# A change to a kernel

A Trainium2 kernel in raw Bass. Each change is traced through the code before it is run; then its result is given, and at the end why.

## The inputs

The reference program's inputs, by name, type and shape:

~~~text
x: float32 [3125, 128]
src: int32 [53125]
dst: int32 [53125]
edge_attr_128: float32 [53125, 128]
edge_type_3: int32 [53125]
edge_weight: float32 [53125]
L0_gnn_W1: float32 [128, 32]
L0_gnn_b1: float32 [32]
L0_gnn_W2: float32 [32, 64]
L0_gnn_b2: float32 [64]
L0_gnn_W3: float32 [64, 128]
L0_gnn_b3: float32 [128]
L1_gnn_w1: float32 [128, 128]
L1_gnn_w2: float32 [128, 128]
L1_gnn_w3: float32 [128, 128]
L1_gnn_w4: float32 [128, 128]
L1_gnn_w5: float32 [128, 128]
L1_gnn_w6: float32 [128, 128]
L1_gnn_mlp_w1: float32 [128, 256]
L1_gnn_mlp_b1: float32 [256]
L1_gnn_mlp_w2: float32 [256, 128]
L1_gnn_mlp_b2: float32 [128]
L1_gnn_gamma: float32 [128]
L1_gnn_beta: float32 [128]
L2_gnn_W: float32 [128, 128]
L2_gnn_b: float32 [128]
L2_gnn_a1: float32 [1]
L2_gnn_gamma: float32 [128]
L2_gnn_beta: float32 [128]
L2_gnn_a2: float32 [1]
L3_gnn_weight: float32 [3, 128, 128]
~~~

## The kernel

This version passes the check below. Parts that the changes do not touch are left out, as marked.

~~~python
import concourse.bass as bass
from concourse import mybir
from contextlib import ExitStack
FP32 = mybir.dt.float32
BF16 = mybir.dt.bfloat16
I32 = mybir.dt.int32
ALU = mybir.AluOpType
ACT = mybir.ActivationFunctionType
AX = mybir.AxisListType
P = 125
GRP = 5
CUT = 3
PARTS = ((0, CUT), (CUT, GRP))
# ... lines 14 to 17 left out
def build(nc, t, out, last_layer=4):
    N, D = t["x"].shape
    E = t["src"].shape[0]
    NT = N // P
    ET = E // P
    GR = ET // GRP
    GE = GRP * P
    BL = E // P
    LB = ET // GRP
# ... lines 27 to 33 left out
    with ctx:
        def sb(name, shape, dt=FP32):
            return ctx.enter_context(nc.sbuf_tensor(name, shape, dt))
        def dram(name, shape, dt=FP32):
            return nc.dram_tensor(name, shape, dt, kind="Internal").ap()
        sems = {}
        def sem(name):
            if name not in sems:
                sems[name] = ctx.enter_context(nc.semaphore(name))
            return sems[name]
        keep_d = dram("keep_d", (E,), BF16)
        reset_d = dram("reset_d", (E + 1,), BF16)
        deg_d = dram("deg_d", (E, 1))
        table = [dram("table1", (N, D1)), dram("table2", (N, D1)), dram("table3", (N, D2)), None,
# ... lines 48 to 59 stand in the diff
        last_edge = sb("last_edge", [P, NT], I32)
        block_row = sb("block_row", [P, NT], I32)
        occupied = sb("occupied", [P, NT])
# ... lines 63 to 69 left out
        w_e3 = sb("w_e3", [D, D])
        w_e5 = sb("w_e5", [D, D])
# ... lines 72 to 81 left out
        own = sb("own", [P, NT, D])
# ... lines 83 to 85 left out
        small = sb("small", [128, 8, NT])
        tmp2n = tmp2[0:P, :].rearrange("p (i d) -> p i d", d=D)
        def ends(d):
            return arena[:, 0:NT * d].rearrange("p (i d) -> p i d", d=d)
        rows = sb("rows", [P, GRP, D])
# ... lines 91 to 97 stand in the diff
        run_m = sb("run_m", [D, 1 + GE])
        logit = sb("logit", [D, GE])
        fall = sb("fall", [D, GE])
        alpha = sb("alpha", [D, GE])
        beta = sb("beta", [D, GE])
        betax = sb("betax", [D, GE])
        eT = sb("eT", [D, GE])
        uT = sb("uT", [D, GE])
        rows_out = sb("rows_out", [P, GRP * 2 * D])
        PS = ctx.enter_context(nc.psum_tensor("PS", [128, 8 * BANK], FP32))
        def bank(b, p, n, at=0):
            return PS[0:p, b * BANK + at:b * BANK + at + n]
        def tiles(dr, p=P):
            return dr.rearrange("(i p) d -> p i d", p=p)
        ctx.enter_context(nc.allow_non_contiguous_dma(reason="index lists and columns of weights, once"))
        block = ctx.enter_context(nc.Block())
        GCN = {0: (D1, table[0], srcT), 1: (D1, table[1], srcT), 2: (D2, table[2], srcT),
               4: (D, table[4], srcT), 5: (D, table[5], relT)}
        ORDER = {0: 0, 1: 1, 2: 2, 4: 3, 5: 4}
        @block.gpsimd
# ... lines 118 to 123 stand in the diff
            nc.gpsimd.iota(block_row[:, :], [[P, NT]], base=0, channel_multiplier=1).then_inc(sem("node_numbers"), 1)
            eng.wait_ge(sem("ident_cleared"), 1)
            nc.gpsimd.affine_select(out=ident[:, :], in_=ident[:, :], compare_op=ALU.not_equal, fill=1.0,
                                    base=0, pattern=[[-1, 128]], channel_multiplier=1).then_inc(sem("const_ready"), 1)
            eng.wait_ge(sem("block_row_ready"), 1)
            dst_blocks = t["dst"].rearrange("(b l) -> b l", l=BL)
            arena_i = arena[:, :].bitcast(I32)
            for i in range(NT):
                eng.indirect_dma_start(out=arena_i[:, i * BL:(i + 1) * BL], out_offset=None, in_=dst_blocks,
                                       in_offset=bass.IndirectOffsetOnAxis(ap=block_row[:, i:i + 1], axis=0)
                                       ).then_inc(sem("block_landed"), 16)
            eng.wait_ge(sem("last_edge_ready"), 1)
            eng.wait_ge(sem("deg_stored"), 16)
            for i in range(NT):
                eng.indirect_dma_start(out=small[0:P, 0, i:i + 1], out_offset=None, in_=deg_d,
                                       in_offset=bass.IndirectOffsetOnAxis(ap=last_edge[:, i:i + 1], axis=0)
                                       ).then_inc(sem("deg_landed"), 16)
            def gather(dst_ap, tab, index):
                return eng.indirect_dma_start(out=dst_ap, out_offset=None, in_=tab,
                                              in_offset=bass.IndirectOffsetOnAxis(ap=index, axis=0))
            def gather_pass(k):
                d, tab, index = GCN[k]
                base = ORDER[k] * GR
                staged = ORDER[k] * (GR + 1) * GRP
                eng.wait_ge(sem(f"table_stored{k}"), 16)
                for b in range(GRP):
                    eng.wait_ge(sem("idx_staged"), staged + b + 1)
                    if base:
                        eng.wait_ge(sem("rows_turned"), (base - 1) * GRP + (b + 1))
                    gather(rows[:, b, 0:d], tab, idx[:, b:b + 1]).then_inc(sem(f"rows_landed{b}"), 16)
                with nc.gpsimd.Fori(1, GR, 1) as g:
                    for b in range(GRP):
                        eng.wait_ge(sem("idx_staged"), g * GRP + (staged + b + 1))
                        nc.gpsimd.nop(nofuse=True)
                        eng.wait_ge(sem("rows_turned"), (g + (base - 1)) * GRP + (b + 1))
                        nc.gpsimd.nop(nofuse=True)
                        gather(rows[:, b, 0:d], tab, idx[:, b:b + 1]).then_inc(sem(f"rows_landed{b}"), 16)
            def fetch_ends(k):
                w = WIDTH[k]
                eng.wait_ge(sem(f"sums_stored{k}"), 1)
# ... lines 164 to 181 stand in the diff
                    for part in range(2):
                        part_gathers(g, part, False)
            for k in range(3):
# ... lines 185 to 193 left out
        def _(eng):
            arrive = sem("edge_lists_landed")
            for n, name in enumerate(("src", "dst", "edge_type_3", "edge_weight")):
# ... lines 197 to 199 left out
                eng.dma_start(view.rearrange("r (j p) -> r j p", j=GRP),
                              t[name].rearrange("(j r p) -> r j p", j=GRP, p=P)).then_inc(arrive, 16)
            blk = sem("blocks_landed")
            own_i = own[:, :, :].rearrange("p i d -> p (i d)").bitcast(I32)
            eng.dma_start(own_i[:, 0:BL], t["dst"].rearrange("(p l) -> p l", l=BL)).then_inc(blk, 16)
            eng.dma_start(own_i[1:P, BL:BL + 1], t["dst"].rearrange("(p l) -> p l", l=BL)[0:P - 1, BL - 1:BL]).then_inc(blk, 16)
            eng.dma_start(own_i[0:1, BL:BL + 1], t["dst"].rearrange("(a n) -> a n", a=1)[:, 0:1]).then_inc(blk, 16)
            eng.dma_start(own[:, :, :].rearrange("p i d -> p (i d)")[:, 2 * BL:3 * BL],
                          t["edge_weight"].rearrange("(p l) -> p l", l=BL)).then_inc(blk, 16)
            own_r = own_i[0:1, 3 * BL:3 * BL + 3 * P].rearrange("a (c p) -> a c p", c=3)
# ... lines 210 to 215 stand in the diff
                loads.append((att_w[:, c, :], t["L1_gnn_" + n]))
            loads += [(w_e3[:, :], t["L1_gnn_w3"]), (w_e5[:, :], t["L1_gnn_w5"]), (mlp1[:, :], t["L1_gnn_mlp_w1"]),
# ... lines 218 to 228 left out
            for dst_ap, src_ap in loads:
                eng.dma_start(dst_ap, src_ap).then_inc(wl, 16)
# ... lines 231 to 233 left out
            eng.dma_start(reset_v[:, 0:E].rearrange("a (p l) -> (a p) l", l=BL), reset_blocks(own)).then_inc(sem("keep_stored"), 16)
            eng.dma_start(reset_v[:, E:E + 1], reset_blocks(own)[0:1, 0:1]).then_inc(sem("keep_stored"), 16)
# ... lines 236 to 238 left out
            eng.wait_ge(sem("carry_row_ready"), 1)
            eng.dma_start(small[0:P, 1, 0:1], carry_row(own)).then_inc(sem("carry_landed"), 16)
# ... lines 241 to 246 stand in the diff
                    src_ap = reset_v[:, bass.ds(g * GE + (a * P + 1), (b - a) * P)]
# ... lines 248 to 283 stand in the diff
            for k, w in ((0, D1), (1, D1), (2, D2)):
# ... lines 285 to 294 stand in the diff
            if last_layer >= 4:
                tab = table[5].rearrange("(r i p) d -> p i r d", p=P, r=NREL)
# ... lines 297 to 302 left out
                eng.sem_inc(sem("table_stored5"), 16)
                stream(5)
            eng.wait_ge(sem("out_ready"), 1)
            eng.dma_start(tiles(out), x[:, :, :]).then_inc(sem("out_stored"), 16)
            eng.wait_ge(sem("out_stored"), 16)
        @block.tensor
        def _(pe):
            count = {"groups": 0, "turned": 0}
            pe.wait_ge(sem("const_ready"), 1)
            for n in range(4):
                pe.wait_ge(sem("lists_float"), n + 1)
                for j in range(GRP):
                    ins = nc.tensor.transpose(bank(n, P, LB, j * LB), list_f(tmp, tmp2, n)[0:LB, j * P:(j + 1) * P], ident[0:LB, 0:LB])
                ins.then_inc(sem("lists_turned"), 1)
            pe.wait_ge(sem("block_rows_float"), 1)
            nc.tensor.matmul(bank(4, P, P), ones[0:1, 0:P], small_row(x6), start=True, stop=True).then_inc(sem("block_first_spread"), 1)
            def to_channels(src, d, ready, value=1):
                pe.wait_ge(sem(ready), value)
                for a in range(0, NT, 4):
# ... lines 322 to 324 left out
                    for i in range(a, min(a + 4, NT)):
                        ins = nc.tensor.transpose(bank(n % 2, d, P, (i - a) * P), src[:, i, 0:d], ident[0:P, 0:P])
# ... lines 327 to 329 left out
            def node_product(w, width, k, per_bank):
                for j, a in enumerate(range(0, NT, per_bank)):
# ... lines 332 to 335 left out
                    for i in range(a, min(a + per_bank, NT)):
                        ins = nc.tensor.matmul(bank(2 + n % 6, P, width, (i - a) * width), xT[0:k, i * P:(i + 1) * P],
                                               w, start=True, stop=True)
                    ins.then_inc(sem("products_ready"), 1)
                    count["groups"] += 1
            def gcn_pass(k):
                d = WIDTH[k]
                base = ORDER[k] * GR
                def forward(g, part, first):
                    a, b = PARTS[part]
                    if not first:
                        pe.wait_ge(sem("scanned"), (g + (base - 1)) * 2 + (part + 1))
                    for i in range(a, b):
                        pe.wait_ge(sem("rows_weighted"), (g + base) * GRP + (i + 1))
                        if d < 128:
                            nc.tensor.nop(nofuse=True)
                        nc.tensor.transpose(bank(part, d, P, (i - a) * P), rows[:, i, 0:d], ident[0:P, 0:P]
                                            ).then_inc(sem("rows_turned"), 1)
                def back(g, part):
                    a, b = PARTS[part]
                    pe.wait_ge(sem("scanned"), (g + base) * 2 + (part + 1))
                    if d < 128:
                        nc.tensor.nop(nofuse=True)
                    for i in range(a, b):
                        ins = nc.tensor.transpose(bank(2 + part, P, d, (i - a) * d), run_s[0:d, i * P:(i + 1) * P], ident[0:d, 0:d])
                    ins.then_inc(sem("sums_turned"), 1)
                forward(0, 0, base == 0)
                forward(0, 1, base == 0)
                with nc.tensor.Fori(0, GR - 1, 1) as g:
                    for part in range(2):
                        pe.wait_ge(sem("rows_out_filled"), (g + base) * 2 + (part + 1))
                        back(g, part)
                        forward(g + 1, part, False)
                for part in range(2):
# ... lines 370 to 378 stand in the diff
                    for i in range(a, b):
                        ins = nc.tensor.transpose(bank(0, D, P, (i - a) * P), e_rows[:, i, :], ident[0:P, 0:P])
                    ins.then_inc(sem("e_turned"), 1)
# ... lines 382 to 401 stand in the diff
                    pe.wait_ge(sem("att_scanned"), g * 2 + (part + 1))
                    pe.wait_ge(sem("att_rows_out_filled"), g * 2 + (part + 1))
                    for i in range(a, b):
# ... lines 405 to 416 stand in the diff
            pe.wait_ge(sem("lists_copied"), 4)
            pe.wait_ge(sem("weights_landed"), 16 * WEIGHT_LOADS)
# ... lines 419 to 427 left out
            to_channels(tmp, D2, "conv3_input")
            node_product(w3[:, :], D, D2, BANK // D)
# ... lines 430 to 436 stand in the diff
                hid = 0
                for a in range(0, NT, 4):
# ... lines 439 to 441 left out
                    for h in range(HD // 128):
                        ins = nc.tensor.matmul(bank(h, 128, m), mlp1[:, h * 128:(h + 1) * 128], xT[:, a * P:a * P + m],
                                               start=True, stop=True)
                        ins.then_inc(sem("hidden_ready"), 1)
# ... lines 446 to 449 left out
                    for i in range(a, min(a + 4, NT)):
                        for h in range(HD // 128):
                            ins = nc.tensor.matmul(bank(2 + n % 6, P, D, (i - a) * D), hidden(eT, uT, h)[:, (i - a) * P:(i - a + 1) * P],
                                                   mlp2[:, h, :], start=(h == 0), stop=(h == HD // 128 - 1))
                    ins.then_inc(sem("products_ready"), 1)
                    count["groups"] += 1
            if last_layer >= 3:
# ... lines 457 to 468 left out
                for a in range(0, NT, 4):
                    n = count["groups"]
                    pe.wait_ge(sem("products_taken"), n - 5)
                    for i in range(a, min(a + 4, NT)):
                        ins = nc.tensor.transpose(bank(2 + n % 6, P, D, (i - a) * D), tmp2[:, i * P:(i + 1) * P], ident[:, :])
# ... lines 474 to 481 left out
        def _(act):
            count = {"turned": 0, "groups": 0, "steps": 0}
            def done(ins):
                count["steps"] += 1
                ins.then_inc(sem("scalar_steps"), 1)
                act.wait_ge(sem("scalar_steps"), count["steps"])
            def copy_channels(d):
                for a in range(0, NT, 4):
# ... lines 490 to 492 left out
                    nc.scalar.activation(xT[0:d, a * P:a * P + m], bank(n % 2, d, m), ACT.Copy).then_inc(sem("channels_copied"), 1)
                    count["turned"] += 1
            def gcn_pass(k):
                d = WIDTH[k]
                base = ORDER[k] * GR
                def weigh(g, part):
                    a, b = PARTS[part]
                    for i in range(a, b):
                        act.wait_ge(sem(f"rows_landed{i}"), (g + (base + 1)) * 16)
                        nc.scalar.activation(rows[:, i, 0:d], rows[:, i, 0:d], ACT.Copy,
                                             scale=weightT[:, bass.ds(g * GRP + i, 1)]).then_inc(sem("rows_weighted"), 1)
                def empty(g, part):
                    a, b = PARTS[part]
                    act.wait_ge(sem("sums_turned"), (g + base) * 2 + (part + 1))
                    nc.scalar.activation(rows_out[:, a * d:b * d], bank(2 + part, P, (b - a) * d), ACT.Copy
# ... lines 508 to 514 stand in the diff
                    act.wait_ge(sem("rows_out_free"), g + (base + 1))
                    for part in range(2):
                        empty(g, part)
                        weigh(g + 1, part)
                act.wait_ge(sem("rows_out_free"), GR + base)
                for part in range(2):
                    empty(GR - 1, part)
            def attention_pass():
                def forward(g, part):
                    a, b = PARTS[part]
                    n = (b - a) * P
                    cols = slice(a * P, b * P)
                    act.wait_ge(sem("e_turned"), g * 2 + (part + 1))
                    nc.scalar.activation(eT[:, cols], bank(0, D, n), ACT.Copy).then_inc(sem("att_e_copied"), 1)
                    act.wait_ge(sem("att_u_turned"), g * 2 + (part + 1))
                    nc.scalar.activation(uT[:, cols], bank(1, D, n), ACT.Copy).then_inc(sem("att_u_copied"), 1)
                def exps(g, part):
                    a, b = PARTS[part]
                    cols = slice(a * P, b * P)
                    c = g * 2 + part
                    act.wait_ge(sem("att_falls_made"), c + 1)
                    nc.scalar.activation(beta[:, cols], fall[:, cols], ACT.Relu)
                    nc.scalar.activation(alpha[:, cols], fall[:, cols], ACT.Relu, scale=-1.0).then_inc(sem("att_clipped"), 1)
# ... lines 538 to 569 stand in the diff
                act.wait_ge(sem("norm_variance"), n + 1)
                nc.scalar.activation(small[0:P, 3, :], small[0:P, 2, :], ACT.Sqrt).then_inc(sem("norm_roots"), 1)
            copy_channels(D)
            act.wait_ge(sem("deg_clamped"), 1)
            nc.scalar.activation(small[0:P, 3, :], small[0:P, 2, :], ACT.Sqrt).then_inc(sem("deg_roots"), 1)
            gcn_pass(0)
            act.wait_ge(sem("elu_input"), 1)
            nc.scalar.activation(tmp2n[:, :, 0:D1], tmp2n[:, :, 0:D1], ACT.Exp).then_inc(sem("elu_exp"), 1)
# ... lines 578 to 580 left out
            nc.scalar.activation(tmp2n[:, :, 0:D2], tmp2n[:, :, 0:D2], ACT.Exp).then_inc(sem("elu_exp"), 1)
# ... lines 582 to 584 left out
            if last_layer >= 2:
                copy_channels(D)
                for i in range(NT):
# ... lines 588 to 593 left out
                    nc.scalar.activation(x6[:, i, :], bank(b, P, D, 3 * D), ACT.Copy).then_inc(sem("products_taken"), 1)
# ... lines 595 to 620 left out
        def _(dve):
            V = nc.vector
            count = {"steps": 0, "groups": 0, "norms": 0}
            def done(ins):
                count["steps"] += 1
                ins.then_inc(sem("vector_steps"), 1)
                dve.wait_ge(sem("vector_steps"), count["steps"])
                return ins
# ... lines 629 to 632 left out
            for n in range(2):
                V.tensor_copy(list_f(tmp, tmp2, n)[0:LB, :], lists_i[:, n * GE:(n + 1) * GE]).then_inc(sem("lists_float"), 1)
            dve.wait_ge(sem("lists_float"), 1)
            V.scalar_tensor_tensor(list_f(tmp, tmp2, 2)[0:LB, :], lists_i[:, 2 * GE:3 * GE], float(N), list_f(tmp, tmp2, 0)[0:LB, :],
                                   ALU.mult, ALU.add).then_inc(sem("lists_float"), 1)
            V.tensor_copy(list_f(tmp, tmp2, 3)[0:LB, :], tmp2[0:LB, 3 * GE:4 * GE]).then_inc(sem("lists_float"), 1)
# ... lines 639 to 648 left out
            dve.sem_inc(sem("keep_ready"), 1)
            rr = own_i[0:1, 3 * BL:3 * BL + 3 * P].rearrange("a (c p) -> a c p", c=3)
            done(V.tensor_copy(small_row(x6), rr[:, 0, :]))
            dve.sem_inc(sem("block_rows_float"), 1)
            sumw = run_w(own)
            done(V.memset(own_f[:, 5 * BL:5 * BL + 1], 0.0))
            done(V.tensor_tensor_scan(sumw, keep_f, own_f[:, 2 * BL:3 * BL], 0.0, ALU.mult, ALU.add))
# ... lines 656 to 662 stand in the diff
            cmp = x6[:, :, 0:P]
            xfirst = small_bc(x6)
            bc_first = bank(4, P, P)
            done(V.tensor_tensor(cmp_buf(arena), bc_first[:, None, :].to_broadcast([P, NT, P]),
                                 node_id[:, :, None].to_broadcast([P, NT, P]), ALU.is_le))
            done(V.tensor_reduce(small[0:P, 4, :], cmp_buf(arena), AX.X, ALU.add))
            done(V.tensor_scalar(small[0:P, 4, :], small[0:P, 4, :], -1.0, 0.0, ALU.add, ALU.max))
            done(V.tensor_copy(block_row[:, :], small[0:P, 4, :]))
            dve.sem_inc(sem("block_row_ready"), 1)
# ... lines 672 to 682 left out
            dve.sem_inc(sem("carry_row_ready"), 1)
# ... lines 684 to 688 left out
            dve.sem_inc(sem("degree_ready"), 1)
            dve.wait_ge(sem("block_landed"), 16 * NT)
            arena_i = arena[:, :].bitcast(I32)
            junk = tmp2[0:P, 0:BL]
            for i in range(NT):
                done(V.tensor_scalar(junk, arena_i[:, i * BL:(i + 1) * BL], node_id[:, i:i + 1], 0.0, ALU.is_le, ALU.add,
                                     accum_out=small[0:P, 5, i:i + 1]))
                done(V.tensor_scalar(junk, arena_i[:, i * BL:(i + 1) * BL], node_id[:, i:i + 1], 0.0, ALU.is_equal, ALU.add,
# ... lines 697 to 702 stand in the diff
            dve.wait_ge(sem("deg_landed"), 16 * NT)
            done(V.tensor_tensor(small[0:P, 0, :], small[0:P, 0, :], occupied[:, :], ALU.mult))
            done(V.tensor_scalar(small[0:P, 0, :], small[0:P, 0, :], 1.0, None, ALU.add))
            done(V.tensor_scalar(small[0:P, 2, :], small[0:P, 0, :], 1e-30, None, ALU.max))
            dve.sem_inc(sem("deg_clamped"), 1)
# ... lines 708 to 724 left out
            def gcn_pass(k):
                d = WIDTH[k]
                base = ORDER[k] * GR
                kbase = k * GR
                def stage(g, b):
                    V.tensor_copy(idx[:, b:b + 1], GCN[k][2][:, bass.ds(g * GRP + b, 1)]).then_inc(sem("idx_staged"), 1)
                def scan(g, part):
# ... lines 732 to 738 left out
                    V.tensor_tensor_scan(run_s[0:d, a * P:b * P], keep[0:d, a * P:b * P], bank(part, d, (b - a) * P),
                                         before, ALU.mult, ALU.add).then_inc(sem("scanned"), 1)
# ... lines 741 to 743 left out
                dve.wait_ge(sem("scanned"), base * 2 + 1)
                scan(0, 1)
                with V.Fori(1, GR, 1) as g:
                    for part in range(2):
                        dve.wait_ge(sem("scanned"), (g + base) * 2 + part)
                        dve.wait_ge(sem("sums_turned"), (g + (base - 1)) * 2 + (part + 1))
# ... lines 750 to 753 left out
            def elu(dst_ap, src_ap, w, n):
                done(V.tensor_scalar(tmp2n[:, :, 0:w], src_ap, 0.0, None, ALU.min))
                dve.sem_inc(sem("elu_input"), 1)
# ... lines 757 to 759 left out
            def layer_norm(dst_ap, src_ap):
# ... lines 761 to 764 left out
                dve.sem_inc(sem("norm_centred"), 1)
                dve.wait_ge(sem("norm_squares"), n + 1)
                done(V.tensor_reduce(small[0:P, 2, :], tmp2n, AX.X, ALU.add))
                done(V.tensor_scalar(small[0:P, 2, :], small[0:P, 2, :], 1.0 / D, EPS, ALU.mult, ALU.add))
                dve.sem_inc(sem("norm_variance"), 1)
                dve.wait_ge(sem("norm_roots"), n + 1)
# ... lines 771 to 782 stand in the diff
                if k == 0:
                    done(V.tensor_tensor(tmp[:, :, 0:w], tmp[:, :, 0:w], chan(row_of["L0_gnn_b1"], NT, w), ALU.add))
                    elu(tmp[:, :, 0:w], tmp[:, :, 0:w], w, 1)
                    done(V.tensor_tensor(own[:, :, 0:w], tmp[:, :, 0:w], each(dinv, w), ALU.mult))
                    dve.sem_inc(sem("table_ready1"), 1)
                elif k == 1:
                    dve.sem_inc(sem("conv2_input"), 1)
# ... lines 790 to 794 left out
                    dve.sem_inc(sem("table_ready2"), 1)
                else:
                    dve.sem_inc(sem("conv3_input"), 1)
# ... lines 798 to 801 left out
                    dve.sem_inc(sem("x_new"), 1)
            def attention_pass():
                def first_half(g, part, first):
# ... lines 805 to 808 left out
                    dve.wait_ge(sem("att_edges_mixed"), c + 1)
                    dve.wait_ge(sem("att_u_copied"), c + 1)
                    V.tensor_tensor(logit[:, cols], bank(2 + part, D, n), uT[:, cols], ALU.mult
                                    ).then_inc(sem("att_logits_made"), 1)
                    if part == 0 and not first:
                        V.tensor_copy(run_m[:, 0:1], run_m[:, GE:GE + 1]).then_inc(sem("att_max_carried"), 1)
                        dve.wait_ge(sem("att_max_carried"), g)
                    dve.wait_ge(sem(f"keep_landed{part}"), (g + (3 * GR + 1)) * 16)
                    dve.wait_ge(sem("att_logits_made"), c + 1)
                    V.tensor_tensor_scan(run_m[:, 1 + a * P:1 + b * P], logit[:, cols], keep[:, cols],
                                         run_m[:, a * P:a * P + 1], ALU.max, ALU.add).then_inc(sem("att_max_scanned"), 1)
                    dve.wait_ge(sem("att_max_scanned"), c + 1)
# ... lines 821 to 824 left out
                def second_half(g, part, first):
# ... lines 826 to 835 left out
                    at = a * P - 1 if part else GE - 1
                    V.tensor_tensor_scan(run_s[:, cols], alpha[:, cols], beta[:, cols], run_s[:, at:at + 1],
                                         ALU.mult, ALU.add)
                    dve.wait_ge(sem("att_betax_made"), c * 2 + 1)
                    V.scalar_tensor_tensor(betax[:, cols], betax[:, cols], SLOPE, betax[:, cols], ALU.mult, ALU.max
                                           ).then_inc(sem("att_betax_made"), 1)
# ... lines 842 to 855 stand in the diff
                second_half(GR - 1, 0, False)
                second_half(GR - 1, 1, False)
            def affine(v):
                done(V.tensor_tensor(v, v, chan(row_of["L1_gnn_gamma"], NT, D), ALU.mult))
                done(V.tensor_tensor(v, v, chan(row_of["L1_gnn_beta"], NT, D), ALU.add))
            if last_layer >= 2:
                count["groups"] += NT
                dve.wait_ge(sem("products_taken"), count["groups"])
# ... lines 864 to 870 stand in the diff
                both = ends(2 * D)
                num, den = both[:, :, 0:D], both[:, :, D:2 * D]
                done(V.tensor_tensor(tmp[:, :, :], k_node, den, ALU.mult))
# ... lines 874 to 881 left out
                dve.sem_inc(sem("mlp_input"), 1)
# ... lines 883 to 888 left out
                dve.sem_inc(sem("x_new"), 1)
            if last_layer >= 3:
                dve.sem_inc(sem("table_ready4"), 1)
# ... lines 892 to 894 left out
                dve.sem_inc(sem("l2_input"), 1)
# ... lines 896 to 916 left out
                dve.sem_inc(sem("l2_variance"), 1)
# ... lines 918 to 922 left out
                dve.sem_inc(sem("l2_normed"), 1)
                products(D, 4, lambda a, m, ps: V.tensor_tensor(x[:, a:a + m, :], ps, x[:, a:a + m, :], ALU.add))
                layer_norm(x[:, :, :], x[:, :, :])
                dve.sem_inc(sem("x_new"), 1)
            if last_layer >= 4:
                for i in range(NT):
# ... lines 929 to 932 left out
                    V.tensor_copy(rel_buf(arena)[:, i % SLOTS, :], bank(2 + n % 6, P, NREL * D)).then_inc(sem("products_taken"), 1)
                    count["groups"] += 1
                    dve.wait_ge(sem("products_taken"), count["groups"])
                    dve.sem_inc(sem("rel_rows_ready"), 1)
                gcn_pass(5)
                dve.wait_ge(sem("ends_landed5"), 16 * NT)
                done(V.tensor_tensor(ends(D), ends(D), each(occupied, D), ALU.mult))
                done(V.scalar_tensor_tensor(x[:, :, :], ends(D), 0.0, x[:, :, :], ALU.max, ALU.add))
                layer_norm(x[:, :, :], x[:, :, :])
# ... lines 942 to 948 stand in the diff
    return a[:, :, :].rearrange("p i d -> p (i d)")
def keep_blocks(own):
# ... lines 951 to 993 left out
~~~

## The check

Each version is built for the chip and then run in the instruction-level simulator with its race detector on. The run must end, and the outputs must be finite and agree with the reference within bounds. A version can fail by a data race, a semaphore race, a deadlock, NaN or inf, wrong values, a read of memory that it has not written, or a refusal by the build. The simulator fills memory that was never written with NaN and refuses most reads of bytes that still belong to an earlier tile. The race detector takes semaphore waits and drains, with what follows from them, as order. Queue order serves between TensorE's matmuls and transposes, except in the row-tile case below; on another engine it does not order a compute instruction's write after an earlier compute instruction's read, whatever the distance. It also counts as data races, when nothing orders them, two engines on one PSUM bank and 32-partition quadrant, reads included; two matmuls from different row tiles of one tiling mode into one bank and quadrant; and two Pool instructions in which different Q7 cores both read or both write the same 16 partitions, the cores being counted from each operand's start partition. A wait on an engine's compute instruction covers its earlier compute instructions. Most reads of SBUF or PSUM bytes last written under another tensor's name are refused, padding included.

## Change 1, to the kernel above

~~~diff
--- before.py
+++ after.py
@@ -48,12 +48,14 @@
                  dram("table5", (N, D)), dram("table6", (NREL * N, D))]
         u_table = dram("u_table", (N, D))
         v_table = dram("v_table", (N, D))
+        spread_v = dram("spread_v", (E + N, D))
+        before_d = dram("before_d", (N + 1,))
         WIDTH = [D1, D1, D2, 2 * D, D, D]
         sums_d = [dram(f"sums{k}", (E, w)) for k, w in enumerate(WIDTH)]
         ident = sb("ident", [128, 128])
         ones = sb("ones", [1, 128])
         srcT = sb("srcT", [P, ET + GRP], I32)
-        dstT = sb("dstT", [P, ET + GRP], I32)
+        dstT = sb("dstT", [P, ET])
         relT = sb("relT", [P, ET + GRP], I32)
         weightT = sb("weightT", [P, ET])
         node_id = sb("node_id", [P, NT])
@@ -91,7 +93,12 @@
         v_rows = sb("v_rows", [P, GRP, D])
         e_rows = sb("e_rows", [P, GRP, D])
         idx = sb("idx", [P, GRP], I32)
-        v_idx = sb("v_idx", [P, GRP], I32)
+        dst_row = sb("dst_row", [P, GE], I32)
+        same = sb("same", [P, GE])
+        zeros = sb("zeros", [P, D])
+        start_dst = sb("start_dst", [LB, GRP], I32)
+        start_v = sb("start_v", [LB, GRP, D])
+        first_edge = sb("first_edge", [P, NT], I32)
         keep = sb("keep", [128, GE], BF16)
         run_s = sb("run_s", [D, GE])
         run_n = sb("run_n", [D, GE])
@@ -118,6 +125,7 @@
         def _(eng):
             nc.gpsimd.memset(ident[:, :], 0.0).then_inc(sem("ident_cleared"), 1)
             nc.gpsimd.memset(ones[:, :], 1.0)
+            nc.gpsimd.memset(zeros[:, :], 0.0)
             nc.gpsimd.memset(run_s[:, :], 0.0)
             nc.gpsimd.memset(run_n[:, :], 0.0)
             nc.gpsimd.memset(run_m[:, :], NEG)
@@ -164,18 +172,25 @@
                 for i in range(NT):
                     gather(arena[:, i * w:(i + 1) * w], sums_d[k], last_edge[:, i:i + 1]).then_inc(sem(f"ends_landed{k}"), 16)
             def attention_pass():
+                eng.wait_ge(sem("first_edge_ready"), 1)
+                eng.wait_ge(sem("uv_ready"), 1)
+                eng.wait_ge(sem("spread_zeroed"), 16 * (ET // NT))
+                for i in range(NT):
+                    eng.indirect_dma_start(out=spread_v, out_offset=bass.IndirectOffsetOnAxis(ap=first_edge[:, i:i + 1], axis=0),
+                                           in_=tmp2n[:, i, :], in_offset=None).then_inc(sem("v_spread"), 16)
+                eng.wait_ge(sem("start_dst_landed"), 16)
                 eng.wait_ge(sem("uv_stored"), 32)
+                for j in range(GRP):
+                    gather(start_v[:, j, :], v_table, start_dst[:, j:j + 1]).then_inc(sem("start_v_landed"), 16)
                 def part_gathers(g, part, first):
                     a, b = PARTS[part]
                     if not first:
-                        eng.wait_ge(sem("att_edges_mixed"), (g - 1) * 2 + (part + 1))
-                    nc.gpsimd.tensor_copy(idx[:, a:b], srcT[:, bass.ds(g * GRP + a, b - a)])
-                    nc.gpsimd.tensor_copy(v_idx[:, a:b], dstT[:, bass.ds(g * GRP + a, b - a)]).then_inc(sem("att_idx_staged"), 1)
+                        eng.wait_ge(sem("att_u_turned"), (g - 1) * 2 + (part + 1))
+                    nc.gpsimd.tensor_copy(idx[:, a:b], srcT[:, bass.ds(g * GRP + a, b - a)]).then_inc(sem("att_idx_staged"), 1)
                     eng.wait_ge(sem("att_idx_staged"), g * 2 + (part + 1))
                     nc.gpsimd.nop(nofuse=True)
                     for i in range(a, b):
                         gather(rows[:, i, :], u_table, idx[:, i:i + 1]).then_inc(sem(f"att_rows_landed{i}"), 16)
-                        gather(v_rows[:, i, :], v_table, v_idx[:, i:i + 1]).then_inc(sem(f"att_rows_landed{i}"), 16)
                 for part in range(2):
                     part_gathers(0, part, True)
                 with nc.gpsimd.Fori(1, GR, 1) as g:
@@ -210,6 +225,7 @@
             for c, at in ((0, 0), (1, BL - 1)):
                 eng.dma_start(own_r[:, c, :], t["dst"].rearrange("(a p l) -> a p l", a=1, l=BL)[:, :, at]).then_inc(blk, 16)
             eng.dma_start(x[:, :, :], tiles(t["x"])).then_inc(sem("x_landed"), 16)
+            eng.dma_start(start_dst[:, :], t["dst"].rearrange("(j r p) -> r j p", j=GRP, p=P)[:, :, 0]).then_inc(sem("start_dst_landed"), 16)
             wl = sem("weights_landed")
             loads = [(w1[:, :], t["L0_gnn_W1"]), (w2[:, :], t["L0_gnn_W2"]), (w3[:, :], t["L0_gnn_W3"])]
             for c, n in enumerate(("w1", "w2", "w4", "w6")):
@@ -241,6 +257,15 @@
             eng.wait_ge(sem("degree_ready"), 1)
             eng.dma_start(deg_d.rearrange("(p l) a -> p (l a)", l=BL), run_w(own)).then_inc(sem("deg_stored"), 16)
             eng.wait_ge(sem("keep_stored"), 48)
+            for c in range(ET // NT):
+                eng.dma_start(tiles(spread_v[0:E, :])[:, c * NT:(c + 1) * NT, :], zeros[:, None, :].to_broadcast([P, NT, D])
+                              ).then_inc(sem("spread_zeroed"), 16)
+            before_v = before_d.rearrange("(a n) -> a n", a=1)
+            eng.wait_ge(sem("last_edge_ready"), 1)
+            eng.dma_start(before_v[:, 0:1], zeros[0:1, 0:1]).then_inc(sem("before_stored"), 16)
+            eng.dma_start(before_v[:, 1:N + 1].rearrange("a (i p) -> (a p) i", p=P), small[0:P, 7, :]).then_inc(sem("before_stored"), 16)
+            eng.wait_ge(sem("before_stored"), 32)
+            eng.dma_start(small[0:P, 6, :], before_v[:, 0:N].rearrange("a (i p) -> (a p) i", p=P)).then_inc(sem("before_landed"), 16)
             def load_keep(k, g, part):
                 a, b = PARTS[part]
                 if k == 3:
@@ -248,36 +273,61 @@
                 else:
                     src_ap = keep_d.rearrange("(a n) -> a n", a=1)[:, bass.ds(g * GE + a * P, (b - a) * P)]
                 eng.dma_start(keep[:, a * P:b * P], src_ap.to_broadcast([128, (b - a) * P])).then_inc(sem(f"keep_landed{part}"), 16)
-            def stream(k, extra=None):
+            def stream(k):
                 d = WIDTH[k]
                 out_v = sums_d[k].rearrange("(i p) d -> p i d", p=P)
-                pre = "att_" if k == 3 else ""
-                base = 0 if k == 3 else ORDER[k] * GR
+                base = ORDER[k] * GR
                 def store(g):
-                    eng.wait_ge(sem(pre + "rows_out_filled"), (g + base) * 2 + (2 + FREE[pre]))
+                    eng.wait_ge(sem("rows_out_filled"), (g + base) * 2 + (2 + FREE))
                     eng.dma_start(out_v[:, bass.ds(g * GRP, GRP), :],
-                                  rows_out[:, 0:GRP * d].rearrange("p (b d) -> p b d", d=d)).then_inc(sem(pre + "sums_written"), 16)
-                    eng.wait_ge(sem(pre + "sums_written"), (g + (base + 1)) * 16)
-                    eng.sem_inc(sem(pre + "rows_out_free"), 1)
-                def edge_rows(g, part):
-                    a, b = PARTS[part]
-                    eng.dma_start(e_rows[:, a:b, :], tiles(t["edge_attr_128"])[:, bass.ds(g * GRP + a, b - a), :]
-                                  ).then_inc(sem(f"e_rows_landed{part}"), 16)
+                                  rows_out[:, 0:GRP * d].rearrange("p (b d) -> p b d", d=d)).then_inc(sem("sums_written"), 16)
+                    eng.wait_ge(sem("sums_written"), (g + (base + 1)) * 16)
+                    eng.sem_inc(sem("rows_out_free"), 1)
                 for part in range(2):
                     load_keep(k, 0, part)
-                    if k == 3:
-                        edge_rows(0, part)
                 with nc.sync.Fori(0, GR - 1, 1) as g:
-                    if k == 3:
-                        for part in range(2):
-                            eng.wait_ge(sem("e_turned"), g * 2 + (part + 1))
-                            edge_rows(g + 1, part)
                     for part in range(2):
-                        eng.wait_ge(sem("att_max_scanned" if k == 3 else "scanned"), (g + base) * 2 + (part + 1))
+                        eng.wait_ge(sem("scanned"), (g + base) * 2 + (part + 1))
                         load_keep(k, g + 1, part)
                     store(g)
                 store(GR - 1)
                 eng.sem_inc(sem(f"sums_stored{k}"), 1)
+            def attention_loads():
+                def edge_rows(g, part):
+                    a, b = PARTS[part]
+                    eng.dma_start(e_rows[:, a:b, :], tiles(t["edge_attr_128"])[:, bass.ds(g * GRP + a, b - a), :]
+                                  ).then_inc(sem(f"e_rows_landed{part}"), 16)
+                def dst_rows(g, part):
+                    a, b = PARTS[part]
+                    src_ap = t["dst"].rearrange("(a n) -> a n", a=1)[:, bass.ds(g * GE + a * P, (b - a) * P)]
+                    eng.dma_start(dst_row[:, a * P:b * P], src_ap.to_broadcast([P, (b - a) * P])
+                                  ).then_inc(sem(f"dst_row_landed{part}"), 16)
+                def spread_rows(g, part):
+                    a, b = PARTS[part]
+                    eng.dma_start(v_rows[:, a:b, :], tiles(spread_v[0:E, :])[:, bass.ds(g * GRP + a, b - a), :]
+                                  ).then_inc(sem(f"v_rows_landed{part}"), 16)
+                for part in range(2):
+                    edge_rows(0, part)
+                    dst_rows(0, part)
+                    load_keep(3, 0, part)
+                eng.wait_ge(sem("v_spread"), 16 * NT)
+                eng.wait_ge(sem("start_v_landed"), 16 * GRP)
+                eng.dma_start(spread_v[0:E, :].rearrange("(j r p) d -> r j p d", j=GRP, p=P)[:, :, 0, :], start_v[:, :, :]
+                              ).then_inc(sem("start_v_stored"), 16)
+                eng.wait_ge(sem("start_v_stored"), 16)
+                for part in range(2):
+                    spread_rows(0, part)
+                with nc.sync.Fori(0, GR - 1, 1) as g:
+                    for part in range(2):
+                        c = g * 2 + (part + 1)
+                        eng.wait_ge(sem("e_turned"), c)
+                        edge_rows(g + 1, part)
+                        eng.wait_ge(sem("att_same_made"), c)
+                        dst_rows(g + 1, part)
+                        eng.wait_ge(sem("att_edges_mixed"), c)
+                        spread_rows(g + 1, part)
+                        eng.wait_ge(sem("att_max_scanned"), c)
+                        load_keep(3, g + 1, part)
             def store_table(k, ap_src):
                 eng.wait_ge(sem(f"table_ready{k}"), 1)
                 eng.dma_start(tiles(table[k]), ap_src).then_inc(sem(f"table_stored{k}"), 16)
@@ -285,10 +335,10 @@
                 store_table(k, own[:, :, 0:w])
                 stream(k)
             if last_layer >= 2:
-                eng.wait_ge(sem("u_ready"), 1)
+                eng.wait_ge(sem("uv_ready"), 1)
                 eng.dma_start(tiles(u_table), tmp[:, :, :]).then_inc(sem("uv_stored"), 16)
                 eng.dma_start(tiles(v_table), tmp2n).then_inc(sem("uv_stored"), 16)
-                stream(3)
+                attention_loads()
             if last_layer >= 3:
                 store_table(4, x[:, :, :])
                 stream(4)
@@ -370,9 +420,10 @@
                     pe.wait_ge(sem("rows_out_filled"), (GR - 1 + base) * 2 + (part + 1))
                     back(GR - 1, part)
             def attention_pass():
-                def forward(g, part, c, first):
+                def forward(g, part, c):
                     a, b = PARTS[part]
                     n = (b - a) * P
+                    later = c is not None and not isinstance(c, int)
                     pe.wait_ge(sem(f"e_rows_landed{part}"), (g + 1) * 16)
                     if c is not None:
                         pe.wait_ge(sem("att_e_copied"), c)
@@ -382,20 +433,22 @@
                     if c is not None:
                         pe.wait_ge(sem("att_u_copied"), c)
                     for i in range(a, b):
-                        pe.wait_ge(sem(f"att_rows_landed{i}"), (g + 1) * 32)
+                        pe.wait_ge(sem(f"att_rows_landed{i}"), (g + 1) * 16)
                         ins = nc.tensor.transpose(bank(1, D, P, (i - a) * P), rows[:, i, :], ident[0:P, 0:P])
                     ins.then_inc(sem("att_u_turned"), 1)
+                    if later:
+                        pe.wait_ge(sem("att_logits_made"), (g - 1) * 2 + (part + 1))
+                    pe.wait_ge(sem(f"v_rows_landed{part}"), (g + 1) * 16)
+                    pe.wait_ge(sem("att_same_made"), g * 2 + (part + 1))
+                    for i in range(a, b):
+                        nc.tensor.matmul(bank(2 + part, D, P, (i - a) * P), v_rows[:, i, :], same[:, i * P:(i + 1) * P],
+                                         start=(i == a), stop=False)
                     pe.wait_ge(sem("att_e_copied"), g * 2 + (part + 1))
-                    if not first:
-                        pe.wait_ge(sem("att_logits_made"), (g - 1) * 2 + (part + 1))
-                    nc.tensor.matmul(bank(2 + part, D, n), w_e3[:, :], eT[:, a * P:b * P], start=True, stop=False)
-                    for i in range(a, b):
-                        ins = nc.tensor.matmul(bank(2 + part, D, P, (i - a) * P), v_rows[:, i, :], ident[0:P, 0:P],
-                                               start=False, stop=(i == b - 1))
-                    ins.then_inc(sem("att_edges_mixed"), 1)
-                    if not first:
-                        pe.wait_ge(sem("att_scanned"), (g - 1) * 2 + (part + 1))
-                    nc.tensor.matmul(bank(4 + part, D, n), w_e5[:, :], eT[:, a * P:b * P], start=True, stop=True
+                    nc.tensor.matmul(bank(2 + part, D, n), w_e3[:, :], eT[:, a * P:b * P], start=False, stop=True
+                                     ).then_inc(sem("att_edges_mixed"), 1)
+                def branch(g, part):
+                    a, b = PARTS[part]
+                    nc.tensor.matmul(bank(4 + part, D, (b - a) * P), w_e5[:, :], eT[:, a * P:b * P], start=True, stop=True
                                      ).then_inc(sem("att_x5_ready"), 1)
                 def back(g, part):
                     a, b = PARTS[part]
@@ -405,12 +458,14 @@
                         nc.tensor.transpose(bank(6, P, D, (i - a) * 2 * D), run_n[:, i * P:(i + 1) * P], ident[:, :])
                         ins = nc.tensor.transpose(bank(6, P, D, (i - a) * 2 * D + D), run_s[:, i * P:(i + 1) * P], ident[:, :])
                     ins.then_inc(sem("att_sums_turned"), 1)
-                forward(0, 0, None, True)
-                forward(0, 1, 1, True)
+                for part in range(2):
+                    forward(0, part, 1 if part else None)
+                    branch(0, part)
                 with nc.tensor.Fori(0, GR - 1, 1) as g:
                     for part in range(2):
+                        forward(g + 1, part, g * 2 + (2 + part))
                         back(g, part)
-                        forward(g + 1, part, g * 2 + (2 + part), False)
+                        branch(g + 1, part)
                 for part in range(2):
                     back(GR - 1, part)
             pe.wait_ge(sem("x_landed"), 16)
@@ -430,7 +485,7 @@
             if last_layer >= 2:
                 to_channels(x, D, "x_new", 1)
                 node_product(att_w[:, :, :].rearrange("p c d -> p (c d)"), 4 * D, D, 1)
-                pe.wait_ge(sem("u_ready"), 1)
+                pe.wait_ge(sem("uv_ready"), 1)
                 attention_pass()
                 to_channels(tmp, D, "mlp_input")
                 pe.wait_ge(sem("channels_copied"), count["turned"])
@@ -508,7 +563,7 @@
                                          ).then_inc(sem("rows_out_filled"), 1)
                 if base == 0:
                     act.sem_inc(sem("rows_out_free"), 1)
-                    act.sem_inc(sem("rows_out_filled"), FREE[""])
+                    act.sem_inc(sem("rows_out_filled"), FREE)
                 weigh(0, 0)
                 weigh(0, 1)
                 with nc.scalar.Fori(0, GR - 1, 1) as g:
@@ -538,32 +593,42 @@
                     act.wait_ge(sem("att_clipped"), c + 1)
                     nc.scalar.activation(beta[:, cols], beta[:, cols], ACT.Exp, scale=-1.0)
                     nc.scalar.activation(alpha[:, cols], alpha[:, cols], ACT.Exp, scale=-1.0).then_inc(sem("att_exps_made"), 1)
-                def empty(g, part):
-                    a, b = PARTS[part]
+                sums_v = tiles(sums_d[3])
+                def empty(g, part, first=False):
+                    a, b = PARTS[part]
+                    if not first:
+                        act.wait_ge(sem(f"att_sums_written{part}"), g * 16)
                     act.wait_ge(sem("att_sums_turned"), g * 2 + (part + 1))
                     nc.scalar.activation(rows_out[:, a * 2 * D:b * 2 * D], bank(6, P, (b - a) * 2 * D), ACT.Copy
                                          ).then_inc(sem("att_rows_out_filled"), 1)
+                    act.wait_ge(sem("att_rows_out_filled"), g * 2 + (part + 2))
+                    act.dma_start(sums_v[:, bass.ds(g * GRP + a, b - a), :],
+                                  rows_out[:, a * 2 * D:b * 2 * D].rearrange("p (b d) -> p b d", d=2 * D)
+                                  ).then_inc(sem(f"att_sums_written{part}"), 16)
                 def forward_later(g, part):
                     act.wait_ge(sem("att_logits_made"), (g - 1) * 2 + (part + 1))
                     act.wait_ge(sem("att_x5_ready"), (g - 1) * 2 + (part + 1))
                     forward(g, part)
-                act.sem_inc(sem("att_rows_out_free"), 1)
-                act.sem_inc(sem("att_rows_out_filled"), FREE["att_"])
+                act.sem_inc(sem("att_rows_out_filled"), 1)
                 forward(0, 0)
                 forward(0, 1)
                 exps(0, 0)
-                with nc.scalar.Fori(0, GR - 1, 1) as g:
+                def step(g, first):
+                    forward_later(g + 1, 0)
                     exps(g, 1)
-                    act.wait_ge(sem("att_rows_out_free"), g + 1)
-                    empty(g, 0)
-                    forward_later(g + 1, 0)
+                    empty(g, 0, first)
+                    forward_later(g + 1, 1)
                     exps(g + 1, 0)
-                    empty(g, 1)
-                    forward_later(g + 1, 1)
+                    empty(g, 1, first)
+                step(0, True)
+                with nc.scalar.Fori(1, GR - 1, 1) as g:
+                    step(g, False)
                 exps(GR - 1, 1)
-                act.wait_ge(sem("att_rows_out_free"), GR)
                 empty(GR - 1, 0)
                 empty(GR - 1, 1)
+                for part in range(2):
+                    act.wait_ge(sem(f"att_sums_written{part}"), GR * 16)
+                act.sem_inc(sem("sums_stored3"), 1)
             def norm_help(n):
                 act.wait_ge(sem("norm_centred"), n + 1)
                 nc.scalar.activation(tmp2n, tmp[:, :, :], ACT.Square).then_inc(sem("norm_squares"), 1)
@@ -656,7 +721,7 @@
             dve.sem_inc(sem("block_sums_ready"), 1)
             for n, target in enumerate((srcT, dstT, relT, weightT)):
                 dve.wait_ge(sem("lists_turned"), n + 1)
-                if n < 3:
+                if n in (0, 2):
                     V.tensor_copy(target[:, ET:ET + GRP], bank(n, P, GRP))
                 V.tensor_copy(target[:, 0:ET], bank(n, P, ET)).then_inc(sem("lists_copied"), 1)
             dve.wait_ge(sem("block_first_spread"), 1)
@@ -697,6 +762,7 @@
                                      accum_out=small[0:P, 6, i:i + 1]))
             done(V.tensor_scalar(occupied[:, :], small[0:P, 6, :], 1.0, None, ALU.min))
             done(V.scalar_tensor_tensor(small[0:P, 5, :], small[0:P, 4, :], float(BL), small[0:P, 5, :], ALU.mult, ALU.add))
+            done(V.tensor_copy(small[0:P, 7, :], small[0:P, 5, :]))
             done(V.tensor_scalar(small[0:P, 5, :], small[0:P, 5, :], -1.0, 0.0, ALU.add, ALU.max))
             done(V.tensor_copy(last_edge[:, :], small[0:P, 5, :]))
             dve.sem_inc(sem("last_edge_ready"), 1)
@@ -771,12 +837,22 @@
                 done(V.reciprocal(small[0:P, 3, :], small[0:P, 3, :]))
                 done(V.tensor_tensor(dst_ap, tmp[:, :, :], each(small[0:P, 3, :], D), ALU.mult))
                 count["norms"] += 1
+            def find_first_edges():
+                first = small[0:P, 6, :]
+                dve.wait_ge(sem("before_landed"), 16)
+                done(V.tensor_scalar(small[0:P, 5, :], node_id[:, :], float(E), None, ALU.add))
+                done(V.tensor_tensor(first, first, small[0:P, 5, :], ALU.subtract))
+                done(V.tensor_tensor(first, first, occupied[:, :], ALU.mult))
+                done(V.tensor_tensor(first_edge[:, :], first, small[0:P, 5, :], ALU.add))
+                dve.sem_inc(sem("first_edge_ready"), 1)
             dve.wait_ge(sem("deg_stored"), 16)
             products(D1, BANK // D1, lambda a, m, ps: V.tensor_tensor(
                 own[:, a:a + m, 0:D1], ps, dinv[:, a:a + m, None].to_broadcast([P, m, D1]), ALU.mult))
             dve.sem_inc(sem("table_ready0"), 1)
             for k, w in ((0, D1), (1, D1), (2, D2)):
                 gcn_pass(k)
+                if k == 1:
+                    find_first_edges()
                 take_ends(k, w)
                 done(V.tensor_tensor(tmp[:, :, 0:w], ends(w), own[:, :, 0:w], ALU.add))
                 done(V.tensor_tensor(tmp[:, :, 0:w], tmp[:, :, 0:w], each(dinv, w), ALU.mult))
@@ -842,14 +918,27 @@
                     dve.wait_ge(sem("att_betax_made"), c * 2 + 2)
                     V.tensor_tensor_scan(run_n[:, cols], alpha[:, cols], betax[:, cols], run_n[:, at:at + 1],
                                          ALU.mult, ALU.add).then_inc(sem("att_scanned"), 1)
+                def compare(g, part):
+                    a, b = PARTS[part]
+                    dve.wait_ge(sem(f"dst_row_landed{part}"), (g + 1) * 16)
+                    for i in range(a, b):
+                        ins = V.tensor_scalar(same[:, i * P:(i + 1) * P], dst_row[:, i * P:(i + 1) * P],
+                                              dstT[:, bass.ds(g * GRP + i, 1)], None, ALU.is_equal)
+                    ins.then_inc(sem("att_same_made"), 1)
+                compare(0, 0)
+                compare(0, 1)
                 first_half(0, 0, True)
+                compare(1, 0)
                 first_half(0, 1, True)
                 second_half(0, 0, True)
+                compare(1, 1)
                 first_half(1, 0, False)
                 second_half(0, 1, True)
                 with V.Fori(1, GR - 1, 1) as g:
+                    compare(g + 1, 0)
                     first_half(g, 1, False)
                     second_half(g, 0, False)
+                    compare(g + 1, 1)
                     first_half(g + 1, 0, False)
                     second_half(g, 1, False)
                 first_half(GR - 1, 1, False)
@@ -864,7 +953,7 @@
                 for v in (tmp[:, :, :], tmp2n, k_node):
                     done(V.scalar_tensor_tensor(v, v, SLOPE, v, ALU.mult, ALU.max))
                 done(V.tensor_scalar(tmp[:, :, :], tmp[:, :, :], float(HEAD) ** -0.5, None, ALU.mult))
-                dve.sem_inc(sem("u_ready"), 1)
+                dve.sem_inc(sem("uv_ready"), 1)
                 dve.wait_ge(sem("uv_stored"), 32)
                 attention_pass()
                 dve.wait_ge(sem("ends_landed3"), 16 * NT)
@@ -942,7 +1031,7 @@
             dve.sem_inc(sem("out_ready"), 1)
 WEIGHT_LOADS = 25
 SLOTS = 6
-FREE = {"": 2, "att_": 1}
+FREE = 2
 GROUPS_BEFORE_UV = 2 + 4 + 7
 BLK = 425
 def flat(a):
~~~

### Trace

1. Hunks in order.
 - Declarations: DRAM `spread_v` (E+N, D) and `before_d` (N+1); `dstT` becomes fp32 [P, ET]; `v_idx` goes; `dst_row`, `same`, `zeros`, `start_dst`, `start_v`, `first_edge` come.
 - Pool: memset of `zeros`; 25 or so scatters `v_spread`; `start_v` gathers; u gathers alone, 16 per row semaphore.
 - Sync: `start_dst` load; zeroing of `spread_v`; `before_d` round trip into `small` row 6; `stream` without k=3; new `attention_loads`.
 - PE: `forward` accumulates `v_rows` x `same` before `w_e3` in bank 2+part; `w_e5` moves to `branch`; `back` comes after `forward`.
 - ACT: `FREE` a scalar; own stores of `rows_out`, new step order, `sums_stored3`.
 - DVE: `dstT` without tail, copy to `small` row 7, `find_first_edges`, `compare`, rename to `uv_ready`.

2. Sizes. `GROUPS_BEFORE_UV = 2 + 4 + 7` fits NT=25 with D=128, D2=64, D1=32, and `BLK = 425` is BL. That gives ET=425, GR=LB=85, GE=625. Zeroing runs `range(ET // NT)` = 17 chunks of 25 tiles = 425 tiles, so all E rows. The sizes divide. SBUF growth is about 8 KB per partition; the total cannot be formed.

3. Is the arithmetic right? `small` row 5 holds block*BL + count(dst<=node), the number of edges up to this node; it goes to row 7 before the -1. `before_v[:, 1:N+1]` gets it, element 0 gets zero, and `[:, 0:N]` is read back: entry n is the count with dst<n, the first edge of n. A node before every edge gives block 0, count 0. `(before-(E+n))*occupied + E+n` is the first edge when occupied, else row E+n, within E+N rows. All values are below 2^24, exact in fp32. Indices are unique, which the Trainium skill's page "DMA: Bandwidth & Descriptors" demands inside one scatter.

4. A tile of 125 sorted edges: each node starting inside has its v row at its first edge, other rows are zero, and row 0 is overwritten by `start_v`. The view `(j r p)` with p=0 matches tile j*LB+r, and `start_dst` uses the same view. If a node starts exactly at row 0, the same value is written. `same[p,q] = dst[q]==dst[p]` selects one nonzero row per q. Does NaN enter by 0*NaN? Rows 0..E-1 are all zeroed first, so no.

5. PSUM flags. Part 0: i=0 `start=True`, i=1,2 `start=False`, then `w_e3` over 375 columns with `start=False`. By the skill's PSUM page, the first clears the bits of the bank; columns 125..374 have clear bits and are overwritten, then `w_e3` adds everywhere. Part 1 starts at i=3 equally. M=128 covers all quadrants, K=125 and 128 share row tile 0.

6. Is `zeros` ordered before sync reads it? The memset precedes `const_ready` on Pool, PE waits for that before `lists_turned`, DVE waits for `lists_turned` before `degree_ready`, and sync waits for `degree_ready`. The memset is covered.

7. `small` row 6: DVE's last printed read is `occupied`, under `done`, before `last_edge_ready`, which sync waits for. DVE reads it again after `before_landed` 16. Row 7 is written under `done` before the same semaphore. Whether the hidden lines 708 to 724 place `dinv` in rows 6 or 7 is not shown. Sync now stops at `last_edge_ready`; DVE needs for it `block_landed` from Pool, whose printed waits there are `ident_cleared` and `block_row_ready`. `deg_stored` is issued earlier on sync, so no circle appears.

8. Scatters: Pool waits `first_edge_ready`, `uv_ready`, `spread_zeroed` 272. The 25 scatters are unordered with each other in DRAM, but their rows are disjoint. Sync waits `v_spread` 400 and `start_v_landed` 80, stores row 0 of each tile, waits 16, then loads `v_rows`. A detector that counted a scatter as the whole tensor would object; the pages say nothing of that. `tmp2n` is rewritten only after `ends_landed3`, downstream of `v_spread` through `v_rows_landed` and PE.

9. Reuse in the loop, g=0, part 0, c=1: `e_turned` 1 frees `e_rows`; `att_same_made` 1 frees `dst_row`; `att_edges_mixed` 1 frees `v_rows`; `att_max_scanned` 1 frees `keep`. Middle g=40, part 1: c=82, matching 40*2+2 of each counter. Last g=83 loads tile group 84. `compare` order is (0,0),(0,1),(1,0),(1,1), then g+1=2..84, so counts agree. Is `same` overwritten under PE? `compare(1,0)` follows `first_half(0,0)`, which waited `att_edges_mixed` 1; `compare(g+1,1)` follows `first_half(g,1)` likewise. That closes it. Pool rewrites `rows` and `idx` after `att_u_turned` of the same part, downstream of the gathers.

10. PE without the removed `att_scanned` wait before `w_e5`: `branch(g+1, part)` follows `back(g, part)`, which waits `att_scanned` g*2+part+1. Bank 4+part has been read. Bank 2+part is guarded by `att_logits_made` (g-1)*2+part+1 in later trips; trip 0 finds it drained before `uv_ready`. Banks 0 and 1 use c = 2 for forward(1,0), 3 for forward(1,1), the preceding copies. Bank 6: back(0,0) wants filled 1 (the initial increment), back(0,1) wants 2, after empty(0,0).

11. ACT moves `forward_later` ahead of `empty`. `eT` is read by PE only in printed lines, guarded by `att_x5_ready`; `uT` by the logits. Hidden lines 826 to 835 could read `uT`, but nothing printed says so. `alpha` and `beta` of part 0 are rewritten after `att_falls_made` of (g+1,0), issued after second_half(g,0) on DVE. `rows_out`: empty(1,0) waits `att_sums_written0` 16, empty(79,1) waits 79*16; the DMA waits filled g*2+part+2, which includes the initial 1. `sums_stored3` follows 85*16 on both.

12. Deadlock, trip g: PE forward(g+1,0) needs ACT's copy, which needs logits and x5 of (g,0) besides PE's own transposes. back(g,0) needs second_half(g,0), whose exps ACT made before. empty(g,0) then runs, PE does forward(g+1,1), ACT copies it, compare(g+1,1) has its `dst_row` since sync needs only (g,0) and (g,1) events, first_half(g+1,0) feeds exps(g+1,0). back(g,1) finds filled g*2+2. No circle appears. The last trip leaves exps(84,1) and two empties, with two `back` calls matching.

13. Operands: `compare` takes int32 data with an fp32 [P,1] scalar, legal by the skill's VectorE page on scalar operands. ACT may issue a HWDGE DMA. `start_v` has 85 partitions.

14. Weighing: no printed line fails. The riskiest new access is `same` rewritten while PE reads it, closed by `dve.wait_ge(sem("att_edges_mixed"), c + 1)` ahead of each `compare`. Residual doubts are the overlapping scatters, then hidden uses of `small` rows 6 and 7. The forecast is a pass.

Verdict before the run: it passes the check (chance of passing: 77 in 100).

### Result

The version passed the check.

## Why change 1 passed

A near version failed with a semaphore race:

~~~text
SemaphoreRace: The program ends on core 0 but no engine of the core is ordered after these semaphore increments. Wait for each on core 0 before the program ends (a plain Pool drain also waits for Pool's own DMAs):
  semaphore $148 start_dst_landed: SP (I-1321) (incremented it to 16)
~~~

From that version to this one:

~~~diff
--- before.py
+++ after.py
@@ -179,4 +179,5 @@
                     eng.indirect_dma_start(out=spread_v, out_offset=bass.IndirectOffsetOnAxis(ap=first_edge[:, i:i + 1], axis=0),
                                            in_=tmp2n[:, i, :], in_offset=None).then_inc(sem("v_spread"), 16)
+                eng.wait_ge(sem("start_dst_landed"), 16)
                 eng.wait_ge(sem("uv_stored"), 32)
                 for j in range(GRP):
~~~

The least conspicuous risk was the new `start_dst` load, issued on sync with `.then_inc(sem("start_dst_landed"), 16)`. Its only printed wait is on Pool: `eng.wait_ge(sem("start_dst_landed"), 16)`. It stands before the gathers that take `start_dst[:, j:j + 1]` as row indices. The near version differs by that line alone. The message reports that no engine is ordered after SP's increment of `start_dst_landed` to 16.

The message shows the rule: a DMA's increment must have an engine ordered after it before the program ends. The DMA page adds that only the full 16 means that all data landed, and that a shared queue does not order a DMA's access after an earlier DMA's write. `uv_stored` at 32, waited on next, did not order Pool after the increment of `start_dst_landed`.

The other new traffic is guarded in print:
- The scatters wait for `spread_zeroed`.
- The row-0 store waits for `v_spread` and `start_v_landed`.
- `spread_rows` waits for `start_v_stored`, then for `att_edges_mixed`.
- From group 1 on, each `compare` follows a `first_half` of its part that waited for `att_edges_mixed`.

The trace in hindsight. The forecast was right. Steps 8 to 12 decided it through the reuse and deadlock checks, but no step names the wait on `start_dst_landed`. Step 8 lists Pool's waits for the scatters and passes over the one ahead of the gathers.

Step 14 is false in "ahead of each `compare`". `compare(0, 0)` and `compare(0, 1)` have no such wait before them in the attention pass and need none there, since no attention matmul has yet read `same`. The wait precedes the compares from group 1 on.

Steps 7 and 11 rest partly on left-out lines, among them the uses of `small`, `uT` and `att_falls_made`. In the simulator, the pass settles the doubts over the 25 scatters and over those rows.

To carry over. When a change adds a DMA with its own semaphore, find the wait for its full count on the engine that first uses the data, and check that some engine is ordered after that increment before the program ends. A wait on a later DMA's semaphore need not stand in for it.
